# Two gated cross-attention layers, one with routed experts, one with ternary feed-forward

A Trainium2 kernel in raw Bass, and a series of changes to it. Each change is traced through the code, then its result is given.

The kernel runs two gated cross-attention layers over B batches, each followed by a feed-forward part: routed experts in the first, ternary weights in the second. SP issues most loads, GpSimd splits the context into high and low fp16 parts (in layer 1 ScalarE makes the high part) and builds the mask bias, TensorE makes scores, transposes and products in PSUM, and ScalarE and VectorE do the exponentials, reductions and copies out of PSUM. `batches` unrolls the first two and last two batches and runs the rest in a loop two at a time, so that `c_in`, `c_stack`, `mask_bias` and `c_group` alternate by parity. Every order between engines, and between Q7 cores of GpSimd where one instruction needs an earlier one, comes from hand-written semaphore counts, which in the batch loops grow by a fixed amount per batch.

## The inputs

The reference program's inputs, by name, type and shape:

~~~text
x: float32 [16, 56, 128]
ctx_1024: float32 [16, 1500, 128]
mask_Bx1xSxS2_if1: int32 [16, 1, 56, 1500]
g_xattn: float32 [2]
g_ffn: float32 [2]
L0_xattn_Wv: float32 [8, 8]
L0_xattn_Wk: float32 [8, 8]
L0_xattn_Wq: float32 [8, 8]
L0_xattn_Wo: float32 [128, 128]
L0_xattn_bo: float32 [128]
L0_ffn_gate_w: float32 [128, 8]
L0_ffn_sh_gate: float32 [128, 256]
L0_ffn_sh_up: float32 [128, 256]
L0_ffn_sh_down: float32 [256, 128]
L0_ffn_rt_gate: float32 [8, 128, 256]
L0_ffn_rt_up: float32 [8, 128, 256]
L0_ffn_rt_down: float32 [8, 256, 128]
L1_xattn_Wq: float32 [1024, 128]
L1_xattn_bq: float32 [1024]
L1_xattn_Wkv: float32 [2048, 128]
L1_xattn_bkv: float32 [2048]
L1_xattn_Wo: float32 [128, 1024]
L1_xattn_bo: float32 [128]
L1_ffn_w_gate: float32 [512, 128]
L1_ffn_w_up: float32 [512, 128]
L1_ffn_w_down: float32 [128, 512]
~~~

## The kernel

This version passes the check below. Parts that the changes do not touch are left out, as marked.

~~~python
import concourse.bass as bass
from concourse import mybir
from contextlib import ExitStack
F32 = mybir.dt.float32
F16 = mybir.dt.float16
BF16 = mybir.dt.bfloat16
I32 = mybir.dt.int32
ALU = mybir.AluOpType
ACT = mybir.ActivationFunctionType
AX = mybir.AxisListType
def wait(engine, semaphore, value):
    if not isinstance(value, int) or value > 0:
        engine.wait_ge(semaphore, value)
def flamingo_kernel(nc, x, ctx_in, mask, g_xattn, g_ffn,
                    wv0, wk0, wq0, wo0, bo0, gate_w, sh_gate, sh_up, sh_down, rt_gate, rt_up, rt_down,
                    wq1, bq1, wkv1, bkv1, wo1, bo1, w_gate, w_up, w_down, out):
    B, S, E = x.shape
    S2 = ctx_in.shape[1]
    H = 16
    D0 = E // H
    D1 = wq1.shape[0] // H
    KC = 12
    KP = S2 // KC
    ROWS = H * S
    NTOK = B * S
    TT = NTOK // 128
    HALF = NTOK // 2
    G = 4
    HG = H // G
    GC = HG * S
    T0 = 8
    R0 = 2 * S
    T1 = ROWS // 128
    UC = KC // 2
    NE = gate_w.shape[1]
    INNER0 = sh_gate.shape[1]
    IC = INNER0 // 128
    INNER1 = w_gate.shape[0]
    JC = INNER1 // 128
    EPS = 1e-5
    NEG = -1e20
    SCALE0 = float(E) ** -0.5
    SCALE1 = float(D1) ** -0.5
    PSCALE = 2.0 ** 14
    ROUND = 1.5 * 2.0 ** 23
    LAST = B // 2 - 1
    ctx = ExitStack()
    with ctx:
        def sb(name, shape, dt=F32):
            return ctx.enter_context(nc.sbuf_tensor(name, shape, dt))
        sems = {}
        def sem(name):
            if name not in sems:
                sems[name] = ctx.enter_context(nc.semaphore(name))
            return sems[name]
# ... lines 56 to 102 left out
        e_row = [sb(f"e_row{p}", [128, S2]) for p in range(2)]
        neg_max = sb("neg_max", [128, T0])
        row_sum = sb("row_sum", [128, T0])
        row_inv = sb("row_inv", [128, T0])
        REGION = 34304
        region = sb("region", [128, REGION])
# ... lines 109 to 127 left out
        c_stack = [carve([96, G, KC, 128], F16) for _ in range(2)]
        mask_in = carve([R0, S2], I32)
        mask_bias = [carve([R0, KC, KP], BF16) for _ in range(2)]
        masked = [carve([R0, S2]) for _ in range(2)]
# ... lines 132 to 150 left out
        out1_w = carve([128, H, 128])
        c_split1 = [carve([128, KC, 2, E], F16) for _ in range(2)]
        c_t1 = [carve([128, 2, KC, 128], F16) for _ in range(2)]
        GROUPS1 = [(0, 4), (4, T1)]
# ... lines 155 to 161 left out
        wk1_sb = carve([128, 8, 128])
        wv1_sb = carve([128, 8, 128])
        wo1_t = carve([128, 8, 128])
        at[0] = 0
# ... lines 166 to 174 left out
        bank = ctx.enter_context(nc.psum_tensor("bank", [128, 8, 512], F32))
        U_BANK = 7
        def pair(u):
            return bank[:, 3 + 2 * (u % 2):5 + 2 * (u % 2), :]
        def pair_flat(u, dt=F32):
            t = pair(u).rearrange("p a b -> p (a b)")
            return t if dt is F32 else t.bitcast(dt)
        def pair_chunks(u, cols):
            return pair_flat(u)[0:KP, 0:UC * 128].rearrange("p (c n) -> p c n", n=128)[:, :, 0:cols]
        block = ctx.enter_context(nc.Block())
        def order(tiles, proj_after, prep_after):
            units = []
            for t in range(tiles):
                units += [("turn", t, 0), ("turn", t, 1)]
                if t == proj_after:
                    units.append(("proj", 0, 0))
                if t == prep_after:
                    units += [("prep", 0, 0), ("prep", 1, 0)]
            return units
        PROJ_AT, PREP_AT = 3, 3
        UNITS = {0: order(T0, PROJ_AT, PREP_AT), 1: order(T1, 3, 4)}
        PREP1_AT = 4
        def unit_no(layer, par, what):
            return par + UNITS[layer].index(what)
        def consumed(layer, b, par, what):
            kind, n, u = what
            tiles = T0 if layer == 0 else T1
            if kind == "turn":
                return sem(f"low_done{layer}"), b * (2 * tiles) + 2 * n + u + 1
            if kind == "proj":
                return sem(f"block_done{layer}"), b + 0
            return sem(f"ct_done{layer}_{n}"), b + 2
        def wait_pair(engine, layer, b, par, what):
            units = UNITS[layer]
            k, back = units.index(what) - 2, 0
            while True:
                if k < 0:
                    k, back = k + len(units), back + 1
                before = units[k]
                first = isinstance(b, int) and b - back == 0
                last = isinstance(b, int) and b - back == B - 1
                if isinstance(b, int) and b - back < 0:
                    if before[0] == "prep" or back > 1:
                        pass
                    n = k - (len(units) - 2)
                    if n in (0, 1):
                        wait(engine, sem(f"ct_done{layer}_{n}"), 1)
                    return
                beyond = isinstance(b, int) and b - back == B
                if beyond or (before[0] == "proj" and first) or (before[0] == "prep" and last):
                    k -= 2
                    continue
                s, v = consumed(layer, b - back, par, before)
                wait(engine, s, v)
                return
        def wait_apart(engine, name, *waits):
            for semaphore, count in waits:
                wait(engine, semaphore, count)
            engine.sem_inc(sem(f"passed_{name}"), 1)
        def batches(engine, body):
            body(0, 0, True, False)
            body(1, 1, False, False)
            with engine.Fori(1, LAST) as i:
                body(i * 2, 0, False, False)
                body(i * 2 + 1, 1, False, False)
            body(B - 2, 0, False, False)
            body(B - 1, 1, False, True)
        def uses(b, par):
            return (b - par) // 2 + 1 if isinstance(b, int) else None
        def per_use(b, par, n):
            if isinstance(b, int):
                return ((b - par) // 2 + 1) * n
            return (b - par) * (n // 2) + n
        def load(engine, name, pairs):
            for dst, src in pairs:
                few = src.shape[-1] * src.shape[0] <= 1024 or len(src.shape) == 2 and src.shape[1] <= 8
                engine.dma_start(dst, src, allow_slow_non_contiguous=few).then_inc(sem(name), 16)
        def head_rows(w, two, rows):
            return w.rearrange("(k h) e -> h k e", h=2 * rows)[two * rows:(two + 1) * rows]
        def sync_load_context(sp, layer, b, par):
            wait_apart(sp, "sp", (sem(f"split_done{layer}"), b - 1))
            sp.dma_start(c_in[par][:], ctx_in[b].rearrange("(p c) e -> p c e", c=KC))\
                .then_inc(sem(f"ctx_in{layer}_{par}"), 16)
        def sync_load_mask(sp, b):
            wait_apart(sp, "sp", (sem("mask_done"), b))
            for two in range(2):
                sp.dma_start(mask_in[two * S:(two + 1) * S, :], mask[b, 0]).then_inc(sem("mask_in"), 16)
        def sync_stack(sp, b, par):
            for each in ((sem("ct_done0_0"), b + 1), (sem("ct_done0_1"), b + 1), (sem("scores0"), (b - 1) * T0)):
                wait_apart(sp, "sp", each)
            for g in range(G):
                for part, low in ((0, 0), (1, 1), (2, 0)):
                    sp.dma_start(c_stack[par][32 * part:32 * part + 32, g],
                                 c_t0[32 * g:32 * g + 32, low]).then_inc(sem(f"stack{par}"), 16)
        @block.sync
        def _(sp):
            load(sp, "in_x", [(x_tok[:], x.rearrange("b s e -> (b s) e").rearrange("(t p) e -> p t e", p=128))])
            for n, w in enumerate((wq0, wk0, wv0)):
                for h in range(H):
                    sp.dma_start(w8[D0 * h:D0 * (h + 1), n, :], w).then_inc(sem("in_w8"), 16)
            load(sp, "in_w0", [(wo0_sb[:], wo0), (bo0_col[:], bo0.rearrange("(e o) -> e o", o=1))])
            sync_load_context(sp, 0, 0, 0)
            sync_load_mask(sp, 0)
            def layer0(b, par, first, last):
                if not last:
                    sync_load_context(sp, 0, b + 1, 1 - par)
                    sync_load_mask(sp, b + 1)
                    sync_stack(sp, b + 1, 1 - par)
            sync_stack(sp, 0, 0)
            batches(sp, layer0)
            wait(sp, sem("split_done0"), B)
            sync_load_context(sp, 1, 0, 0)
            def layer1(b, par, first, last):
                if not last:
                    sync_load_context(sp, 1, b + 1, 1 - par)
            batches(sp, layer1)
            sp.wait_ge(sem("final"), TT)
            for t in range(TT):
                sp.dma_start(out.rearrange("b s e -> (b s) e")[128 * t:128 * (t + 1), :], x_tok[:, t, :])\
                    .then_inc(sem("stored"), 16)
            sp.wait_ge(sem("stored"), 16 * TT)
        def pool_rstd(pool, layer):
            pool.wait_ge(sem("ln_var"), TT * (layer + 1))
            pool.tensor_scalar(rstd[:], mean_var[:, :, 1], EPS, None, ALU.add).then_inc(sem("ln_eps"), 1)
            pool.wait_ge(sem("ln_eps"), layer + 1)
            pool.tensor_tensor(rstd[:], rstd[:], half_neg[:], ALU.pow).then_inc(sem("ln_rstd"), 1)
        @block.gpsimd
        def _(pool):
            for m in (ident, ident16, ident_b):
                pool.memset(m[:], 0.0).then_inc(sem("const_0"), 1)
            pool.memset(ones_f[:], 1.0).then_inc(sem("const_0"), 1)
            pool.memset(half_neg[:], -0.5).then_inc(sem("const_0"), 1)
            pool.memset(head_of[:], 1.0).then_inc(sem("const_0"), 1)
            pool.memset(expert_row[:], 0.0).then_inc(sem("const_0"), 1)
            pool.memset(a_heads[:], 0.0).then_inc(sem("const_0"), 1)
            pool.memset(v_heads[:], 0.0).then_inc(sem("const_0"), 1)
            pool.memset(c_split0[:], 0.0).then_inc(sem("const_0"), 1)
            pool.wait_ge(sem("const_0"), 10)
            for m in (ident, ident16, ident_b):
                pool.affine_select(out=m[:], in_=m[:], compare_op=ALU.not_equal, fill=1.0, base=0,
                                   pattern=[[-1, 128]], channel_multiplier=1).then_inc(sem("const"), 1)
            pool.affine_select(out=head_of[:], in_=head_of[:], compare_op=ALU.is_ge, fill=0.0, base=0,
                               pattern=[[-D0, H]], channel_multiplier=1).then_inc(sem("const"), 1)
            pool.wait_ge(sem("const"), 4)
            pool.affine_select(out=head_of[:], in_=head_of[:], compare_op=ALU.is_ge, fill=0.0, base=D0 - 1,
                               pattern=[[D0, H]], channel_multiplier=-1).then_inc(sem("const"), 1)
            pool.affine_select(out=expert_row[:], in_=expert_row[:], compare_op=ALU.not_equal, fill=1.0, base=0,
                               pattern=[[-1, NE], [0, 128]], channel_multiplier=1).then_inc(sem("const"), 1)
            for e in range(NE):
                pool.memset(expert_id[:, e:e + 1], float(e - NE)).then_inc(sem("const"), 1)
            pool_rstd(pool, 0)
            def split0(b, par):
                wait_apart(pool, "pool", (sem(f"ctx_in0_{par}"), per_use(b, par, 16)), (sem("ct_turned0"), 2 * b))
                high, low = c_split0[0:KP, :, 0, :], c_split0[0:KP, :, 1, :]
                pool.tensor_copy(high, c_in[par][:]).then_inc(sem("high0"), 1)
                pool.wait_ge(sem("high0"), b + 1)
                pool.tensor_tensor(low, c_in[par][:], high, ALU.subtract).then_inc(sem("low0"), 1)
                wait_apart(pool, "pool", (sem("pv_done0"), G * (b - 1)))
                grouped = c_group[par][:]
                for g in range(G):
                    pool.tensor_copy(grouped[:, :, g, 0:32], c_split0[0:KP, :, 0, 32 * g:32 * g + 32])\
                        .then_inc(sem("group_done"), 1)
                wait_apart(pool, "pool", (sem("low0"), b + 1))
                for g in range(G):
                    ins = pool.tensor_copy(grouped[:, :, g, 32:64], c_split0[0:KP, :, 1, 32 * g:32 * g + 32])
                    ins.then_inc(sem("group_done"), 1)
                wait(pool, sem("group_done"), (b + 1) * (2 * G))
                pool.sem_inc(sem("split_done0"), 1)
            def mask0(b, par):
                wait_apart(pool, "pool", (sem("mask_in"), (b + 1) * 32), (sem("max_done0"), (b - 1) * T0))
                pool.tensor_scalar(mask_bias[par][:], mask_in[:].rearrange("q (p c) -> q c p", c=KC),
                                   0.0, NEG, ALU.is_equal, ALU.mult).then_inc(sem("mask_done"), 1)
            split0(0, 0)
            mask0(0, 0)
            def layer0(b, par, first, last):
                if not last:
                    split0(b + 1, 1 - par)
                    mask0(b + 1, 1 - par)
            batches(pool, layer0)
            pool_rstd(pool, 1)
            pool_rstd(pool, 2)
            for p in range(2):
                pool.wait_ge(sem("residual"), TT)
                pool.memset(c_split1[p], 0.0).then_inc(sem("pad1"), 1)
            def layer1(b, par):
                pool.wait_ge(sem("high1"), b + 1)
                high = c_split1[par][0:KP, :, 0, :]
                pool.tensor_tensor(c_split1[par][0:KP, :, 1, :], c_in[par][:], high, ALU.subtract)\
                    .then_inc(sem("split_done1"), 1)
            layer1(0, 0)
            batches(pool, lambda b, par, first, last: None if last else layer1(b + 1, 1 - par))
            pool_rstd(pool, 3)
        def pe_norm_t(pe, layer):
            pe.wait_ge(sem("ln_norm"), TT * (layer + 1))
            wait(pe, sem("const"), 1)
            for t in range(TT):
                pe.transpose(bank[:, t // 4, 128 * (t % 4):128 * (t % 4 + 1)], x_norm[:, t, :], ident[:])\
                    .then_inc(sem("ln_turned"), 1)
        def pe_block_turn(pe, n):
            pe.wait_ge(sem("block_ready"), n + 1)
            for t in range(TT):
                pe.transpose(bank[:, 5 + t // 4, 128 * (t % 4):128 * (t % 4 + 1)],
                             block_t[:, 128 * t:128 * (t + 1)], ident[:]).then_inc(sem("block_turned"), 1)
        def pe_scores0(pe, b, par, t):
            if t == 0:
                pe.wait_ge(sem(f"stack{par}"), per_use(b, par, 12 * 16))
            wait(pe, sem("max_done0"), b * T0 + t)
            for k in range(3):
                last = pe.matmul(bank[0:R0, k, 0:4 * KP], q0[:, b, R0 * t:R0 * (t + 1)],
                                 c_stack[par][:, t // 2, 4 * k:4 * k + 4, 0:KP], start=True, stop=True)
            last.then_inc(sem("scores0"), 1)
        def pe_turn(pe, layer, b, par, t):
            rows, tiles = (R0, T0) if layer == 0 else (128, T1)
            pe.wait_ge(sem("exp_done0" if layer == 0 else "norm_done1"), b * tiles + t + 1)
            for u in range(2):
                wait_pair(pe, layer, b, par, ("turn", t, u))
                n = unit_no(layer, par, ("turn", t, u))
                for c in range(UC):
                    k = UC * u + c
                    last = pe.transpose(pair(n)[0:KP, c // 4, 128 * (c % 4):128 * (c % 4) + rows],
                                        e_row[(t + par * (tiles % 2)) % 2][0:rows, KP * k:KP * (k + 1)],
                                        ident[0:rows, 0:rows])
                last.then_inc(sem(f"turned{layer}"), 1)
        def pe_prep(pe, layer, b, par):
            src = c_split0 if layer == 0 else c_split1[par]
            for n in range(2):
                if isinstance(b, int) and b == 0:
                    if n == 0:
                        wait(pe, sem("const"), 3)
                else:
                    wait_pair(pe, layer, b - 1, 1 - par, ("prep", n, 0))
                if layer == 0:
                    pe.wait_ge(sem("low0" if n else "high0"), b + 1)
                else:
                    pe.wait_ge(sem("split_done1" if n else "high1"), b + 1)
# ... lines 410 to 414 left out
        def pe_pv0(pe, b, par, g, part):
            if part == 0:
                pe.wait_ge(sem("low_done0"), b * (2 * T0) + 4 * (g + 1))
                wait(pe, sem("u_done0"), b * G + g)
                pe.wait_ge(sem("group_done"), (b + 1) * (2 * G))
            for c in range(UC * part, UC * part + UC):
                for lo, p in ((0, p_high0), (64, p_low0)):
                    last = pe.matmul(bank[lo:lo + 64, U_BANK, 0:GC], c_group[par][:, c, g, :],
                                     p[g % 2][:, c, :], start=(c == 0), stop=(c == KC - 1))
            if part == 1:
                last.then_inc(sem("pv_done0"), 1)
                pe.wait_ge(sem("inv_done0"), b * G + g + 1)
                for n in range(2):
# ... lines 428 to 432 left out
        def pe_proj(pe, layer, b, par):
            pe.wait_ge(sem("u_done0"), b * G) if layer == 0 else pe.wait_ge(sem("u_done1"), b * 2)
            wait_pair(pe, layer, b, par, ("proj", 0, 0))
            n = unit_no(layer, par, ("proj", 0, 0))
            for h in range(H):
                rhs = u0[:, h // HG, S * (h % HG):S * (h % HG + 1)] if layer == 0 else u1[:, S * h:S * (h + 1)]
                last = pe.matmul(pair(n)[:, 0, 0:S], (out0_w if layer == 0 else out1_w)[:, h, :], rhs,
                                 start=(h == 0), stop=(h == H - 1))
            last.then_inc(sem(f"projected{layer}"), 1)
# ... lines 442 to 453 left out
        def pe_pv1(pe, b, par, grp, part):
# ... lines 455 to 459 left out
            for c in range(4 * part, 4 * part + 4):
                for cl, p in ((0, p_high1), (0, p_low1), (1, p_high1)):
                    last = pe.matmul(bank[:, U_BANK, 0:cols], c_split1[par][0:KP, c, cl, :], p[grp][:, c, :],
                                     start=(c == 0 and cl == 0 and p is p_high1),
                                     stop=(c == KC - 1 and cl == 1))
# ... lines 465 to 467 left out
        def _(pe):
# ... lines 469 to 491 left out
            def layer0(b, par, first, last):
                for t in range(T0):
                    if t < T0 - 1:
                        pe_scores0(pe, b, par, t + 1)
                    elif not last:
# ... lines 497 to 530 left out
            def hot_rows(n):
                half, e = n // (NE + 1), n % (NE + 1)
                if e < NE:
                    r = half * NE + e
                    wait(pe, sem("x_exp"), r)
                    pe.matmul(bank[:, 0, 0:HALF], expert_row[:, e, :], one_hot_t[:, HALF * half:HALF * (half + 1)],
                              start=True, stop=True).then_inc(sem("hot_rows"), 1)
            def down(m):
                n, ic = m // IC, m % IC
                half, e = n // (NE + 1), n % (NE + 1)
                pe.wait_ge(sem("act0"), m + 1)
                last = pe.matmul(bank[:, 5 + half, 0:HALF], d_w[:, e, ic, :], act0[:, m % 2, :],
                                 start=(e == 0 and ic == 0), stop=(e == NE and ic == IC - 1))
                last.then_inc(sem("down0"), 1)
            hot_rows(0)
            for m in range(2 * (NE + 1) * IC):
                n, ic = m // IC, m % IC
                half, e = n // (NE + 1), n % (NE + 1)
                if ic == 0:
                    if n + 1 < 2 * (NE + 1):
                        hot_rows(n + 1)
                    if e < NE:
                        pe.wait_ge(sem("x_exp"), half * NE + e + 1)
                moving = x_exp[:, (half * NE + e) % 2, :] if e < NE else x_norm_t[:, HALF * half:HALF * (half + 1)]
                wait(pe, sem("act0"), m - 1)
                for w, at in ((g_w, 0), (u_w, 1)):
                    pe.matmul(bank[:, 1 + 2 * (m % 2) + at, 0:HALF], w[:, e, 128 * ic:128 * (ic + 1)], moving,
                              start=True, stop=True).then_inc(sem("up0"), 1)
                if m >= 1:
                    down(m - 1)
            down(2 * (NE + 1) * IC - 1)
            pe.wait_ge(sem("block_out"), 2)
            pe_block_turn(pe, 1)
            pe.wait_ge(sem("in_w1"), 16 * 8)
            pe.wait_ge(sem("in_bv"), 16 * 2)
            for n in range(16):
                src = (wq1_sb if n < 8 else wo1_sb)[:, n % 8, :]
                pe.transpose(bank[:, n // 4, 128 * (n % 4):128 * (n % 4 + 1)], src, ident[:])\
                    .then_inc(sem("w1_turned"), 1)
            pe.wait_ge(sem("w1_t"), 4)
            for h in range(H):
                lo, k = 64 * (h % 2), h // 2
                last = pe.matmul(bank[:, 2 * (h % 2) + k // 4, 128 * (k % 4):128 * (k % 4 + 1)], wv1_sb[lo:lo + 64, h // 2, :],
                                 wo1_t[lo:lo + 64, h // 2, :], start=True, stop=True)
            last.then_inc(sem("w1_out"), 1)
            for k in range(8):
                last = pe.matmul(bank[:, 4, 0:1], wo1_t[:, k, :], bv1_col[:, k:k + 1], start=(k == 0), stop=(k == 7))
            last.then_inc(sem("w1_bias"), 1)
            pe.wait_ge(sem("w1_out_sb"), 4)
            pe_norm_t(pe, 2)
            pe.wait_ge(sem("ln_t"), 6)
            for n in range(16):
                k, half = n // 2, n % 2
                if n >= 4:
                    pe.wait_ge(sem("q1_proj"), n - 3)
                pe.matmul(bank[:, n % 4, 0:HALF], wq1_t[:, k, :], x_norm_t[:, HALF * half:HALF * (half + 1)],
                          start=True, stop=True).then_inc(sem("q1_made"), 1)
            for n in range(2 * H):
                h, half = n // 2, n % 2
                lo = 64 * (h % 2)
                pe.wait_ge(sem("q1_proj"), 16 if n < 4 else 16)
                if n >= 4:
                    pe.wait_ge(sem("q1_low"), n - 3)
                pe.matmul(bank[:, n % 4, 0:HALF], wk1_sb[lo:lo + 64, h // 2, :],
                          q1_proj[lo:lo + 64, h // 2, HALF * half:HALF * (half + 1)], start=True, stop=True)\
                    .then_inc(sem("qk1_made"), 1)
            pe.wait_ge(sem("q1_low"), 2 * H)
            pe_prep(pe, 1, 0, 0)
            pe_scores1(pe, 0, 0, 0)
            def layer1(b, par, first, last):
                for t in range(T1):
                    if t < T1 - 1:
                        pe_scores1(pe, b, par, t + 1)
                    elif not last:
                        pe_scores1(pe, b + 1, 1 - par, 0)
                    pe_turn(pe, 1, b, par, t)
                    if t < 3 and not first:
                        pe_pv1(pe, b - 1, 1 - par, 1, t)
                    if t >= 4:
                        pe_pv1(pe, b, par, 0, t - 4)
                    if t == 3 and not first:
                        pe_proj(pe, 1, b, par)
                    if t == PREP1_AT and not last:
                        pe_prep(pe, 1, b + 1, 1 - par)
# ... lines 615 to 633 left out
            def up1(t):
                wait(pe, sem("act1"), t - 1)
                for n in range(2):
                    pe.matmul(bank[:, 2 * (t % 2) + n, :], xq_t[:, t, :],
                              w_tern_t[:, n].rearrange("p a b -> p (a b)"), start=True, stop=True)\
                        .then_inc(sem("up1"), 1)
# ... lines 640 to 656 left out
        def act_norm_t(act, layer):
            for n in range(2):
                act.wait_ge(sem("ln_turned"), TT * layer + (4 if n == 0 else TT))
                cols = 512 if n == 0 else NTOK - 512
                act.copy(x_norm_t[:, 512 * n:512 * n + cols], bank[:, n, 0:cols]).then_inc(sem("ln_t"), 1)
        def act_exp0(act, b, par, t):
            act.wait_ge(sem("max_done0"), b * T0 + t + 1)
            wait(act, sem("turned0"), (b * T0 + t - 1) * 2)
            act.activation(e_row[t % 2][0:R0, :], masked[t % 2][:], ACT.Exp, bias=neg_max[0:R0, t:t + 1],
                           scale=-1.0, accum_out=row_sum[0:R0, t:t + 1]).then_inc(sem("exp_done0"), 1)
        def act_high0(act, b, par, t):
            g = t // 2
            for u in range(2):
                act.wait_ge(sem("turned0"), (b * T0 + t) * 2 + u + 1)
                if t % 2 == 0 and u == 0:
                    wait(act, sem("pv_done0"), b * G + g - 1)
                act.activation(p_high0[g % 2][:, UC * u:UC * (u + 1), R0 * (t % 2):R0 * (t % 2 + 1)],
                               pair_chunks(unit_no(0, par, ("turn", t, u)), R0), ACT.Copy, scale=PSCALE)\
                    .then_inc(sem("high_done0"), 1)
        def act_inv0(act, b, par, g):
            act.wait_ge(sem("inv_spread"), b * G + g + 1)
            wait(act, sem("u_done0"), b * G + g)
            act.copy(inv_b[:], bank[:, U_BANK, 256:256 + GC]).then_inc(sem("inv_sb"), 1)
        def act_block(act, layer, b, par):
            act.wait_ge(sem(f"projected{layer}"), b)
            act.activation(block_t[:, bass.ds((b - 1) * S, S)], pair(unit_no(layer, par, ("proj", 0, 0)))[:, 0, 0:S],
                           ACT.Identity, bias=(bo0_col if layer == 0 else bias1)[:]).then_inc(sem(f"block_done{layer}"), 1)
        def act_exp1(act, b, par, t):
            act.wait_ge(sem("max_done1"), b * T1 + t + 1)
            wait(act, sem("turned1"), (b * T1 + t - 1) * 2)
            act.activation(e_row[(t + par) % 2][:], bank[:, 0:3, 0:4 * KP], ACT.Exp, bias=neg_max[:, t:t + 1],
                           accum_out=row_sum[:, t:t + 1]).then_inc(sem("exp_done1"), 1)
        def act_high1(act, b, par, t):
            grp = 0 if t < 4 else 1
            at = t - GROUPS1[grp][0]
            for u in range(2):
                act.wait_ge(sem("turned1"), (b * T1 + t) * 2 + u + 1)
                if at == 0 and u == 0:
                    wait(act, sem("pv_done1"), (b - 1) * 2 + grp + 1)
                act.copy(p_high1[grp][:, UC * u:UC * (u + 1), 128 * at:128 * (at + 1)],
                         pair_chunks(unit_no(1, par, ("turn", t, u)), 128)).then_inc(sem("high_done1"), 1)
        def act_u1(act, b, par, grp):
            a, z = GROUPS1[grp]
            act.wait_ge(sem("pv_done1"), b * 2 + grp + 1)
            if grp == 0:
                wait(act, sem("projected1"), b)
            act.activation(u1[:, 128 * a:128 * z], bank[:, U_BANK, 0:128 * (z - a)], ACT.Copy, scale=1.0 / PSCALE)\
                .then_inc(sem("u_done1"), 1)
        def act_split1(act, b, par):
            act.wait_ge(sem(f"ctx_in1_{par}"), per_use(b, par, 16))
            wait(act, sem("pv_done1"), (b - 1) * 2)
            act.copy(c_split1[par][0:KP, :, 0, :], c_in[par][:]).then_inc(sem("high1"), 1)
        @block.scalar
        def _(act):
# ... lines 711 to 736 left out
            def layer0(b, par, first, last):
                for t in range(T0):
                    if t % 2 == 0 and t >= 4:
                        act_inv0(act, b, par, t // 2 - 2)
                    elif t % 2 == 0 and not first:
                        act_inv0(act, b - 1, 1 - par, t // 2 + 2)
                    act_high0(act, b, par, t)
                    if t < T0 - 1:
                        act_exp0(act, b, par, t + 1)
                    elif not last:
# ... lines 747 to 764 left out
            for two in range(2):
                load(act, "in_w1", [(wk1_sb[64 * two:64 * two + 64], kv[two, 0]), (wv1_sb[64 * two:64 * two + 64], kv[two, 1])])
            act_norm_t(act, 1)
            act.wait_ge(sem("top"), 1)
# ... lines 769 to 787 left out
            act.wait_ge(sem("block_out"), 2)
            act.sem_inc(sem("block_ready"), 1)
            act.wait_ge(sem("w1_turned"), 16)
            for n in range(4):
# ... lines 792 to 806 left out
            for n in range(2 * H):
                h, half = n // 2, n % 2
                act.wait_ge(sem("qk1_made"), n + 1)
                act.activation(q1[:, 0, 8 * half:8 * half + 8, S * h:S * (h + 1)],
                               bank[:, n % 4, 0:HALF].rearrange("p (b s) -> p b s", s=S), ACT.Copy, scale=SCALE1)\
                    .then_inc(sem("q1_high"), 1)
            act.wait_ge(sem("pad1"), 2)
            act_split1(act, 0, 0)
            def layer1(b, par, first, last):
                for t in range(T1):
                    if t == 0 and not first:
                        act_u1(act, b - 1, 1 - par, 0)
                    if t == 3 and not first:
                        act_u1(act, b - 1, 1 - par, 1)
                    if t == 4 and not first:
                        act_block(act, 1, b, par)
                    act_high1(act, b, par, t)
                    if t < T1 - 1:
                        act_exp1(act, b, par, t + 1)
                    elif not last:
                        act_exp1(act, b + 1, 1 - par, 0)
                    if t == 3 and not last:
                        act_split1(act, b + 1, 1 - par)
# ... lines 830 to 840 left out
            act.wait_ge(sem("xq_turned"), 1)
            act.copy(xq_t[:].rearrange("p a b -> p (a b)"), bank[:, 4, 0:448].bitcast(BF16)).then_inc(sem("xq_t"), 1)
            def turned_h(t):
                act.wait_ge(sem("hq_turned"), t + 1)
                wait(act, sem("down1"), t - 1)
                act.copy(hq_t[:, t % 2].rearrange("p a b -> p (a b)"), bank[:, 4 + t % 2, 0:256].bitcast(BF16))\
                    .then_inc(sem("hq_t"), 1)
            for t in range(TT):
                act.wait_ge(sem("up1"), 2 * t + 1)
                wait(act, sem("act1"), t - 1)
                act.activation(silu1[:, t % 2, :], bank[:, 2 * (t % 2), :], ACT.Silu, scale=x_deq[:, t, 0:1])\
                    .then_inc(sem("silu1"), 1)
                if t >= 1:
                    turned_h(t - 1)
            turned_h(TT - 1)
        def dve_norm(dve, layer):
            for t in range(TT):
                if layer == 0:
                    dve.wait_ge(sem("in_x"), 16)
                else:
                    dve.wait_ge(sem("residual"), TT * (layer - 1) + t + 1)
                dve.bn_stats(stats[:, t, :], x_tok[:, t, :]).then_inc(sem("ln_stats"), 1)
            for t in range(TT):
                dve.wait_ge(sem("ln_stats"), TT * layer + t + 1)
                dve.bn_aggr(mean_var[:, t, :], stats[:, t, :]).then_inc(sem("ln_var"), 1)
            dve.wait_ge(sem("ln_rstd"), layer + 1)
            if layer == 2:
                dve.wait_ge(sem("xs_turned"), 1)
            for t in range(TT):
                dve.tensor_scalar(x_norm[:, t, :], x_tok[:, t, :], mean_var[:, t, 0:1], rstd[:, t:t + 1],
                                  ALU.subtract, ALU.mult).then_inc(sem("ln_norm"), 1)
        def dve_residual(dve, n, gate):
            for t in range(TT):
                dve.wait_ge(sem("block_turned"), TT * n + TT)
                dve.scalar_tensor_tensor(x_tok[:, t, :], bank[:, 5 + t // 4, 128 * (t % 4):128 * (t % 4 + 1)],
                                         tanh_g[:, gate:gate + 1], x_tok[:, t, :], ALU.mult, ALU.add)\
                    .then_inc(sem("residual"), 1)
        def dve_max0(dve, b, par, t):
            if t == 0:
                dve.wait_ge(sem("mask_done"), b + 1)
            wait_apart(dve, "dve", (sem("scores0"), b * T0 + t + 1), (sem("exp_done0"), b * T0 + t - 1))
            dve.tensor_tensor_reduce(out=masked[t % 2][:].rearrange("p (a k) -> p a k", a=3),
                                     in0=bank[0:R0, 0:3, 0:4 * KP],
                                     in1=mask_bias[par][:].rearrange("p (a c) k -> p a (c k)", a=3),
                                     scale=-SCALE0, scalar=3.0e38, op0=ALU.add, op1=ALU.min,
                                     accum_out=neg_max[0:R0, t:t + 1]).then_inc(sem("max_done0"), 1)
        def dve_low0(dve, b, par, t):
            g = t // 2
            for u in range(2):
                dve.wait_ge(sem("high_done0"), (b * T0 + t) * 2 + u + 1)
                cols = slice(R0 * (t % 2), R0 * (t % 2 + 1))
                dve.scalar_tensor_tensor(p_low0[g % 2][:, UC * u:UC * (u + 1), cols],
                                         pair_chunks(unit_no(0, par, ("turn", t, u)), R0), PSCALE,
                                         p_high0[g % 2][:, UC * u:UC * (u + 1), cols], ALU.mult, ALU.subtract)\
                    .then_inc(sem("low_done0"), 1)
        def dve_inv0(dve, b, par, g):
            dve.wait_ge(sem("exp_done0"), b * T0 + 2 * g + 2)
            wait(dve, sem("inv_spread"), (b - 1) * G + g + 1)
            dve.tensor_scalar(row_sum[0:R0, 2 * g:2 * g + 2], row_sum[0:R0, 2 * g:2 * g + 2], PSCALE, None, ALU.mult)\
                .then_inc(sem("sum_scaled"), 1)
            dve.wait_ge(sem("sum_scaled"), b * G + g + 1)
            dve.reciprocal(row_inv[0:R0, 2 * g:2 * g + 2], row_sum[0:R0, 2 * g:2 * g + 2]).then_inc(sem("inv_done0"), 1)
        def dve_u0(dve, b, par, g):
            dve.wait_ge(sem("inv_sb"), b * G + g + 1)
            if g == 0:
                wait(dve, sem("projected0"), b)
            dve.tensor_tensor(u0[:, g, :], bank[:, U_BANK, 0:GC], inv_b[:], ALU.mult).then_inc(sem("u_done0"), 1)
        def dve_context(dve, layer, b, par):
            dst = c_t0 if layer == 0 else c_t1[par]
            first = isinstance(b, int) and b == 0
            for n in range(2):
                dve.wait_ge(sem(f"ct_turned{layer}"), 2 * b + n + 1)
                if layer == 0 and n == 0 and not first:
                    dve.wait_ge(sem(f"stack{1 - par}"), per_use(b - 1, 1 - par, 12 * 16))
                if layer == 1 and n == 0:
                    wait(dve, sem("scores1"), (b - 1) * T1)
                no = unit_no(layer, 1 - par, ("prep", n, 0)) if not first else len(UNITS[layer]) - 1 + n
                dve.tensor_copy(dst[:, n].rearrange("p c k -> p (c k)"), pair_flat(no, F16)[:, 0:KC * 128])\
                    .then_inc(sem(f"ct_done{layer}_{n}"), 1)
        def dve_max1(dve, b, par, t):
            dve.wait_ge(sem("scores1"), b * T1 + t + 1)
            wait(dve, sem("exp_done1"), (b - 1) * T1 + t + 1)
            dve.tensor_reduce(neg_max[:, t:t + 1], bank[:, 0:3, 0:4 * KP], AX.XY, ALU.max, negate=True)\
                .then_inc(sem("max_done1"), 1)
        def dve_norm1(dve, b, par, t):
            dve.wait_ge(sem("exp_done1"), b * T1 + t + 1)
            dve.reciprocal(row_inv[:, t:t + 1], row_sum[:, t:t + 1]).then_inc(sem("inv_done1"), 1)
            dve.wait_ge(sem("inv_done1"), b * T1 + t + 1)
            e = e_row[(t + par) % 2][:]
            dve.tensor_scalar(e, e, row_inv[:, t:t + 1], PSCALE, ALU.mult, ALU.mult).then_inc(sem("norm_done1"), 1)
        def dve_low1(dve, b, par, t):
            grp = 0 if t < 4 else 1
            at = t - GROUPS1[grp][0]
            for u in range(2):
                dve.wait_ge(sem("high_done1"), (b * T1 + t) * 2 + u + 1)
                part = (slice(None), slice(UC * u, UC * (u + 1)), slice(128 * at, 128 * (at + 1)))
                dve.tensor_tensor(p_low1[grp][part], pair_chunks(unit_no(1, par, ("turn", t, u)), 128),
                                  p_high1[grp][part], ALU.subtract).then_inc(sem("low_done1"), 1)
        @block.vector
        def _(dve):
            dve_norm(dve, 0)
            dve.wait_ge(sem("in_w8"), 16 * 3 * H)
            dve.wait_ge(sem("const"), 6 + NE)
            for n in range(3):
                dve.tensor_tensor(block_diag[:, n, :].rearrange("p (h d) -> p h d", d=D0),
# ... lines 946 to 957 left out
            for _ in range(7):
                dve.sem_inc(sem("w0_sb"), 1)
            for n in range(2 * H):
                h, half = n // 2, n % 2
# ... lines 962 to 967 left out
            def layer0(b, par, first, last):
                for t in range(T0):
                    if t < T0 - 1:
                        dve_max0(dve, b, par, t + 1)
                    elif not last:
# ... lines 973 to 1041 left out
            def layer1(b, par, first, last):
                for t in range(T1):
                    nxt = (b, par, t + 1) if t < T1 - 1 else (b + 1, 1 - par, 0)
                    if not (last and t == T1 - 1):
                        dve_max1(dve, *nxt)
                    if t == PREP1_AT + 1 and not last:
                        dve_context(dve, 1, b + 1, 1 - par)
                    dve_low1(dve, b, par, t)
                    if not (last and t == T1 - 1):
                        dve_norm1(dve, *nxt)
# ... lines 1052 to 1091 left out
            def finish(t):
                dve.wait_ge(sem("down1"), t + 1)
                dve.scalar_tensor_tensor(x_tok[:, t, :], bank[:, 6 + t % 2, 0:128], h_deq[:, t:t + 1], x_tok[:, t, :],
                                         ALU.mult, ALU.add).then_inc(sem("final"), 1)
# ... lines 1096 to 1122 left out
def diagonal(t):
    dims = [list(d) for d in t.ap]
    step = dims[1][0]
    return bass.AP(tensor=t.tensor, offset=t.offset, ap=[dims[0], [step + 8, dims[1][1]], [1, 8]])
_INS = ['x', 'ctx_1024', 'mask_Bx1xSxS2_if1', 'g_xattn', 'g_ffn', 'L0_xattn_Wv', 'L0_xattn_Wk', 'L0_xattn_Wq',
# ... lines 1128 to 1130 left out
def build(nc, arrays_of):
    args = [nc.dram_tensor(f"in_{n}", a.shape, mybir.dt.from_np(a.dtype), kind="ExternalInput").ap()
            for n, a in arrays_of.items()]
    out = nc.dram_tensor("out_x", arrays_of['x'].shape, F32, kind="ExternalOutput").ap()
    flamingo_kernel(nc, *args, out)
def kernel(**inputs):
    import numpy as np
    import concourse.bacc as bacc
    from concourse.bass_utils import run_bass_kernel_spmd
    nc = bacc.Bacc("TRN2", target_bir_lowering=False, num_devices=1)
    arrays = {n: np.ascontiguousarray(inputs[n]) for n in _INS}
    build(nc, arrays)
    r = run_bass_kernel_spmd(nc, [{f"in_{n}": a for n, a in arrays.items()}], core_ids=[0])
    return r.results[0]["out_x"]
~~~

## The check

Each version is built for the chip and then run in the instruction-level simulator with its race detector on. The run must end, and the outputs must be finite and agree with the reference within bounds. A version can fail by a data race (a PSUM bank conflict among them), a semaphore race, a deadlock, NaN or inf, wrong values, a read of memory that it has not written, or a refusal by the build. The simulator fills memory that was never written with NaN and refuses most reads of bytes that still belong to an earlier tile.

## Change 1, to the kernel above

This one passes the check and is taken as given; a later change starts from it.

~~~diff
--- before.py
+++ after.py
@@ -256,12 +256,13 @@
             sp.dma_start(c_in[par][:], ctx_in[b].rearrange("(p c) e -> p c e", c=KC))\
                 .then_inc(sem(f"ctx_in{layer}_{par}"), 16)
         def sync_load_mask(sp, b):
-            wait_apart(sp, "sp", (sem("mask_done"), b))
+            wait(sp, sem("mask_done"), b)
             for two in range(2):
                 sp.dma_start(mask_in[two * S:(two + 1) * S, :], mask[b, 0]).then_inc(sem("mask_in"), 16)
         def sync_stack(sp, b, par):
-            for each in ((sem("ct_done0_0"), b + 1), (sem("ct_done0_1"), b + 1), (sem("scores0"), (b - 1) * T0)):
-                wait_apart(sp, "sp", each)
+            for n in range(2):
+                wait(sp, sem(f"ct_done0_{n}"), b + 1)
+            wait(sp, sem("scores0"), (b - 1) * T0)
             for g in range(G):
                 for part, low in ((0, 0), (1, 1), (2, 0)):
                     sp.dma_start(c_stack[par][32 * part:32 * part + 32, g],
@@ -324,7 +325,8 @@
                 pool.memset(expert_id[:, e:e + 1], float(e - NE)).then_inc(sem("const"), 1)
             pool_rstd(pool, 0)
             def split0(b, par):
-                wait_apart(pool, "pool", (sem(f"ctx_in0_{par}"), per_use(b, par, 16)), (sem("ct_turned0"), 2 * b))
+                pool.wait_ge(sem(f"ctx_in0_{par}"), per_use(b, par, 16))
+                wait(pool, sem("ct_turned0"), 2 * b)
                 high, low = c_split0[0:KP, :, 0, :], c_split0[0:KP, :, 1, :]
                 pool.tensor_copy(high, c_in[par][:]).then_inc(sem("high0"), 1)
                 pool.wait_ge(sem("high0"), b + 1)
~~~

## Change 2, to the kernel above

~~~diff
--- before.py
+++ after.py
@@ -569,8 +569,8 @@
                     .then_inc(sem("w1_turned"), 1)
             pe.wait_ge(sem("w1_t"), 4)
             for h in range(H):
-                lo, k = 64 * (h % 2), h // 2
-                last = pe.matmul(bank[:, 2 * (h % 2) + k // 4, 128 * (k % 4):128 * (k % 4 + 1)], wv1_sb[lo:lo + 64, h // 2, :],
+                lo = 64 * (h % 2)
+                last = pe.matmul(bank[:, h // 4, 128 * (h % 4):128 * (h % 4 + 1)], wv1_sb[lo:lo + 64, h // 2, :],
                                  wo1_t[lo:lo + 64, h // 2, :], start=True, stop=True)
             last.then_inc(sem("w1_out"), 1)
             for k in range(8):
~~~

The change places the sixteen products of `wv1_sb` and `wo1_t` in `bank` in head order, four heads to a bank, where even and odd heads had separate pairs of banks. Two things are to be checked: whether the copy out of `bank` gives each head its own slot of `out1_w`, and whether matmuls with operands on partitions 0–63 and 64–127 may write one bank in succession.

The removed line put head h in bank `2 * (h % 2) + k // 4` at column `128 * (k % 4)`; the new one uses bank `h // 4` and column `128 * (h % 4)`. Bank 0, columns 128 to 255, held head 2 and now holds head 1. The diff leaves the copy alone, so a copy that suited the old placement fills head 2's slot of `out1_w` with head 1's product, and `pe_proj` pairs it with head 2's columns of `u1`. That fault acts only once the copy runs.

An earlier one lies in the loop. With `lo = 64 * (h % 2)`, head 0's operands start at partition 0 and head 1's at 64, which are two row tiles of the array and can run concurrently. Both matmuls write all 128 partitions of bank 0. The `w1_t` wait comes before the loop and `w1_out` rises after it; between the two stands no wait.

The Trainium skill, page "PSUM — Partial Sum Buffer", states that different row tiles may not write one bank quadrant at once and that software must order them. Heads 0 and 1 race on bank 0, and 128 columns each make it an error on the chip too.

Verdict: it fails with a data race.

Result: the version failed with a data race.

~~~text
PsumBankConflict: PSUM bank conflict (core 0): PE WRITE(bank) and the earlier PE WRITE(bank) both use PSUM bank 0, partitions 0-31, and nothing orders them: the earlier instruction is PE instruction #4464 and engine PE is only synchronized with PE instructions through #4463. PSUM collision: two Tensor Engine matmuls from different row tiles (stationary operands at SBUF partitions 0 and 64, tiling mode 64x128) write the same PSUM bank quadrant (partitions 0-127 and 0-127) without ordering. The PE array runs different row tiles of one tiling mode concurrently; on trn2 this is NRT error 1004 (PSUM_COLLISION) at 4 or more fp32 columns per matmul and silently wrong sums at 1-2 columns. Order the two with a semaphore wait, or put them on different banks. (neuron-cc's scheduler fences such pairs, in a pass concourse does not run; Tile serializes the accesses to each PSUM bank.)
[cut]
~~~

## Change 3, to the kernel above

~~~diff
--- before.py
+++ after.py
@@ -334,14 +334,15 @@
                 for g in range(G):
                     pool.tensor_copy(grouped[:, :, g, 0:32], c_split0[0:KP, :, 0, 32 * g:32 * g + 32])\
                         .then_inc(sem("group_done"), 1)
-                wait_apart(pool, "pool", (sem("low0"), b + 1))
+                pool.wait_ge(sem("low0"), b + 1)
                 for g in range(G):
                     ins = pool.tensor_copy(grouped[:, :, g, 32:64], c_split0[0:KP, :, 1, 32 * g:32 * g + 32])
                     ins.then_inc(sem("group_done"), 1)
-                wait(pool, sem("group_done"), (b + 1) * (2 * G))
-                pool.sem_inc(sem("split_done0"), 1)
+                pool.wait_ge(sem("group_done"), (b + 1) * (2 * G))
+                pool.engine_nop().then_inc(sem("split_done0"), 1)
             def mask0(b, par):
-                wait_apart(pool, "pool", (sem("mask_in"), (b + 1) * 32), (sem("max_done0"), (b - 1) * T0))
+                pool.wait_ge(sem("mask_in"), (b + 1) * 32)
+                wait(pool, sem("max_done0"), (b - 1) * T0)
                 pool.tensor_scalar(mask_bias[par][:], mask_in[:].rearrange("q (p c) -> q c p", c=KC),
                                    0.0, NEG, ALU.is_equal, ALU.mult).then_inc(sem("mask_done"), 1)
             split0(0, 0)
~~~

The change uses plain waits in place of `wait_apart` for `low0` in `split0` and for both semaphores of `mask0`, and raises `split_done0` from an `engine_nop` instead of `sem_inc`. Two things are to be checked: whether `split_done0` rises only after the batch's `group_done` count is reached, and whether the `mask_in` and `max_done0` waits both hold before `mask_bias[par]` is written.

Each call of `split0` issues 8 grouped copies, `G` = 4 from the high half and 4 from the low half, and each raises `group_done` by 1. The low ones stand behind `pool.wait_ge(sem("low0"), b + 1)`, so the subtract that writes `low`, the last read of `c_in[par]`, is complete before they start. The wait for `(b + 1) * (2 * G)` equals all copies issued through batch b; with one missing the count is short by one. `engine_nop` is queued behind that wait, so its increment of `split_done0` follows the count just as the sequencer's `sem_inc` did. `sync_load_context`, which asks for `b - 1`, therefore refills `c_in[par]` only after batch b − 2 is split.

In `mask0` both waits are passed in turn before the `tensor_scalar` issues. `mask_in` gets 2 × 16 = 32 per batch, and `sync_load_mask` starts a pair only at `mask_done` ≥ b, so the full count is that batch's data. `max_done0` gets 8 per batch; `(b - 1) * T0` ends the reads of `mask_bias[par]` by batch b − 2. For batches 0 and 1 that count is not positive, and the buffer has no earlier reader.

Verdict: it passes the check.

Result: the version passed the check.

## Change 4, on top of change 1

~~~diff
--- before.py
+++ after.py
@@ -256,7 +256,7 @@
             sp.dma_start(c_in[par][:], ctx_in[b].rearrange("(p c) e -> p c e", c=KC))\
                 .then_inc(sem(f"ctx_in{layer}_{par}"), 16)
         def sync_load_mask(sp, b):
-            wait(sp, sem("mask_done"), b)
+            wait_apart(sp, "sp", (sem("mask_done"), b))
             for two in range(2):
                 sp.dma_start(mask_in[two * S:(two + 1) * S, :], mask[b, 0]).then_inc(sem("mask_in"), 16)
         def sync_stack(sp, b, par):
@@ -325,8 +325,7 @@
                 pool.memset(expert_id[:, e:e + 1], float(e - NE)).then_inc(sem("const"), 1)
             pool_rstd(pool, 0)
             def split0(b, par):
-                pool.wait_ge(sem(f"ctx_in0_{par}"), per_use(b, par, 16))
-                wait(pool, sem("ct_turned0"), 2 * b)
+                wait_apart(pool, "pool", (sem(f"ctx_in0_{par}"), per_use(b, par, 16)), (sem("ct_turned0"), 2 * b))
                 high, low = c_split0[0:KP, :, 0, :], c_split0[0:KP, :, 1, :]
                 pool.tensor_copy(high, c_in[par][:]).then_inc(sem("high0"), 1)
                 pool.wait_ge(sem("high0"), b + 1)
~~~

The change puts `wait_apart` back in `sync_load_mask` and at the head of `split0`, and leaves the plain waits of `sync_stack` as they are. Two things are to be checked: whether the waits on `ct_done0_0`, `ct_done0_1` and `scores0` all hold before `c_stack[par]` is overwritten, and whether `split0` rewrites `c_split0` only after `c_in[par]` has landed and `ct_turned0` has reached its count.

`c_stack[par]` was last read by `pe_scores0` of batch b − 2, whose tiles each raise `scores0` once, on the third of three matmuls that complete in program order. Eight tiles per batch make `(b - 1) * T0` the count after batch b − 2. The DMAs read both halves of `c_t0`; `dve_context` raises `ct_done0_0` and `ct_done0_1` once per batch, and `sync_stack` waits for each at `b + 1`. All three waits precede the 12 DMAs in SP's queue. `c_t0` stays intact meanwhile, because `dve_context` waits for the previous batch's 12 × 16 = 192 on its `stack` semaphore.

`wait_apart` calls `wait` for each pair it is given and only then increments its `passed_` semaphore, so `split0` passes both counts before the copy into `high`. For b = 5, `per_use(5, 1, 16)` is 48: three odd loads of 16. `ct_turned0` counts two per batch, so `2 * b` ends the reads of `c_split0` by earlier transposes, and the previous call's `group_done` wait ended GpSimd's own. `sync_load_mask` likewise holds at `mask_done` ≥ b before it refills `mask_in`.

Verdict: it passes the check.

Result: the version passed the check.
